# A change to a kernel

A Trainium2 kernel in raw Bass for eight cores. Each change is traced through the code before it is run; then its result is given, and at the end why.

## The inputs

The reference program's inputs, by name, type and shape, before any split over the cores:

~~~text
L0_attn_a_x: float32 [2, 2048, 256]
L0_attn_a_wq: float32 [256, 48]
L0_attn_a_wk: float32 [256, 48]
L0_attn_a_wv: float32 [256, 256]
L0_attn_a_wo: float32 [256, 256]
L0_attn_a_head_dirs: float32 [16, 3]
L0_attn_a_scale: float32 [1]
L0_attn_b_w_qkv: float32 [768, 256]
L0_attn_b_b_qkv: float32 [768]
L0_attn_b_w_out: float32 [256, 256]
L0_attn_b_b_out: float32 [256]
L0_ffn_router_w: float32 [256, 8]
L0_ffn_router_b: float32 [8]
L0_ffn_expert_w: float32 [8, 256, 256]
L0_ffn_expert_b: float32 [8, 256]
~~~

## The kernel

This version passes the check below. Parts that the changes do not touch are left out, as marked.

~~~python
from contextlib import ExitStack
import numpy as np
import concourse.bass as bass
from concourse import mybir
F32 = mybir.dt.float32
BF16 = mybir.dt.bfloat16
ALU = mybir.AluOpType
ACT = mybir.ActivationFunctionType
AX = mybir.AxisListType.X
ds = bass.ds
P = 128
N_CORES = 8
B, T, C, H = 2, 2048, 256, 16
HD = C // H
KC = C // P
NT = T // P
CH = 4
NCH = NT // CH
CW = CH * P
NE = 8
CORES_PER_BATCH = N_CORES // B
OWN = T // CORES_PER_BATCH
OWN_TILES = OWN // P
CHUNK_STEPS = 3
LN_EPS = 1e-5
MASKED = -1e30
BANK = 512
A_TERMS = [(0, 0), (0, 1), (0, 2), (1, 0), (1, 1), (2, 0)]
A_D = 4
A_ROWS = A_D * len(A_TERMS)
A_K = A_ROWS + 3
LAG = 3
RING1, RING2 = 3, 3
TURN_OUT_AT, TURN_MAX_AT = 2, 6
NORMALISE_AT = 14
CLIP = 1.0 - 1e-7
POWER = -3.2
# ... lines 38 to 43 stand in the diff
        self.eng, self.sem, self.base, self.n = eng, sem, base, 0
    def __call__(self, ins):
        self.n += 1
        ins.then_inc(self.sem, 1)
        self.eng.wait_ge(self.sem, self.base + self.n)
def hybrid_kernel(nc, io):
    with ExitStack() as whole:
        def sb(name, shape, dt=F32, ctx=whole):
            return ctx.enter_context(nc.sbuf_tensor(name, shape, dt))
        def ps(name, shape, dt=F32, ctx=whole):
            return ctx.enter_context(nc.psum_tensor(name, shape, dt))
        VO = sb("VO", [P, H, NT, HD])
        STATS = sb("STATS", [P, 2, NT])
        MEAN, RS = STATS[:, 0, :], STATS[:, 1, :]
        identf = sb("identf", [P, P])
        X = sb("X", [P, NT, C])
        own_out = X[:, CH:CH + OWN_TILES, :]
        parts_a = {s: nc.dram_tensor(f"parts_a_{s}", [H, len(A_TERMS), A_D, T], BF16).ap() for s in "qk"}
        parts_b = {s: nc.dram_tensor(f"parts_b_{s}", [H, 3, HD, T], BF16).ap() for s in "qk"}
        def stats_scratch(name, ctx):
            return (sb(name + "_moments", [P, CH, 6], ctx=ctx), sb(name + "_meanvar", [P, CH, 2], ctx=ctx),
                    sb(name + "_wait_word", [P, 1], ctx=ctx))
        def chunk_stats(link, n, scratch):
            moments, meanvar, word = scratch
            nc.vector.memset(word[:], 0.0)
            for t in range(CH):
                last = nc.vector.bn_stats(moments[:, t, :], X[:, ds(n * CH + t, 1), :].rearrange("p a n -> p (a n)"))
            link(last)
            nc.vector.memset(word[:], 0.0)
            for t in range(CH):
                last = nc.vector.bn_aggr(meanvar[:, t, :], moments[:, t, :])
            link(last)
            nc.vector.tensor_scalar(MEAN[:, ds(n * CH, CH)], meanvar[:, :, 0], 1.0, None, ALU.mult)
            link(nc.vector.tensor_scalar(RS[:, ds(n * CH, CH)], meanvar[:, :, 1], LN_EPS, None, ALU.add))
        def normalise_tile(out, tile):
            return nc.vector.tensor_scalar(out, X[:, ds(tile, 1), :].rearrange("p a n -> p (a n)"),
                                           MEAN[:, ds(tile, 1)], RS[:, ds(tile, 1)], ALU.subtract, ALU.mult)
        def rstd_stage(name):
            with ExitStack() as ctx:
                rooted = ctx.enter_context(nc.semaphore(name + "_rooted"))
                with nc.Block() as block:
                    @block.scalar
                    def _(act):
                        nc.scalar.activation(RS[:], RS[:], ACT.Sqrt).then_inc(rooted, 1)
                    @block.vector
                    def _(dve):
                        dve.wait_ge(rooted, 1)
                        nc.vector.reciprocal(RS[:], RS[:])
        def load_stage():
            with ExitStack() as ctx:
                st = stats_scratch("ld", ctx)
                x_in = [ctx.enter_context(nc.semaphore(f"x_in{c}")) for c in range(NCH)]
                consts_in = ctx.enter_context(nc.semaphore("consts_in"))
                steps = ctx.enter_context(nc.semaphore("ld_steps"))
                with nc.Block() as block:
                    @block.sync
                    def _(sp):
                        for c in range(NCH):
                            sp.dma_start(X[:, c * CH:(c + 1) * CH, :],
                                         io["x"][c * CW:(c + 1) * CW].rearrange("(t p) c -> p t c", p=P)).then_inc(x_in[c], 16)
                        sp.dma_start(identf[:], io["ident"]).then_inc(consts_in, 16)
                        sp.wait_ge(consts_in, 16)
                    @block.vector
                    def _(dve):
                        for c in range(NCH):
                            dve.wait_ge(x_in[c], 16)
                            chunk_stats(Linked(dve, steps, c * CHUNK_STEPS), c, st)
        def project_a_stage():
            with ExitStack() as ctx:
                def sem(name):
                    return ctx.enter_context(nc.semaphore("pa_" + name))
                wqk = sb("pa_wqk", [P, KC, 112], ctx=ctx)
                wv = sb("pa_wv", [P, KC, C], ctx=ctx)
                spread = sb("pa_spread", [112, P], ctx=ctx)
                qscale = sb("pa_qscale", [P, 1], ctx=ctx)
                xn = sb("pa_xn", [P, CH, C], ctx=ctx)
                xnT = [sb(f"pa_xnT{i}", [P, KC, CW], ctx=ctx) for i in range(2)]
                qk3 = sb("pa_qk3", [112, CW], ctx=ctx)
# ... lines 122 to 223 left out
        def attention_a_stage():
            units1 = [(i, c, min(c + BANK, (i + 1) * P)) for i in range(NT) for c in range(0, (i + 1) * P, BANK)]
            units2 = [(i, max(i * P, c), c + BANK) for i in range(NT) for c in range(0, T, BANK) if c + BANK > i * P]
            n1, n2 = len(units1), len(units2)
            pt_bufs = 4
            with ExitStack() as ctx:
                def sem(name):
                    return ctx.enter_context(nc.semaphore("aa_" + name))
# ... lines 232 to 236 left out
                vst = [sb(f"aa_vst{i}", [P, NT, 32], ctx=ctx) for i in range(2)]
# ... lines 238 to 240 left out
                pmax = sb("aa_pmax", [P, CH, NT], ctx=ctx)
                negmax = sb("aa_negmax", [P, NT], ctx=ctx)
                mrest = sb("aa_mrest", [P, NT], ctx=ctx)
                mparts = sb("aa_mparts", [P, P], BF16, ctx=ctx)
                zeros = sb("aa_zeros", [P, NT], ctx=ctx)
                word = sb("aa_word", [P, 1], ctx=ctx)
                mrow = sb("aa_mrow", [3 * NT, P], BF16, ctx=ctx)
# ... lines 248 to 274 left out
                with nc.Block() as block:
# ... lines 276 to 310 left out
                    def _(dve):
                        link = Linked(dve, clear_steps)
                        for stack in q1 + k1:
                            nc.vector.memset(stack[:].bitcast(mybir.dt.uint32), 0)
                        for v in vst:
                            link(nc.vector.memset(v[:], 0.0))
                            nc.vector.memset(v[:, :, HD], 1.0)
# ... lines 318 to 323 left out
                        def normalise(head):
                            dve.wait_ge(u_turned, head + 1)
                            nc.vector.reciprocal(rsum[:], u_view[:, :, :, HD]).then_inc(summed, 1)
                            dve.wait_ge(summed, head + 1)
                            nc.vector.tensor_tensor(head_out(head), u_view[:, :, :, 0:HD],
                                                    rsum[:].unsqueeze(3).broadcast_to([P, CH, CH, HD]),
                                                    ALU.mult).then_inc(normalised, 1)
                        def maxima(head, before=None):
# ... lines 332 to 342 left out
                            steps(nc.vector.tensor_scalar(negmax[:], pmax[:, 0, :], -1.0, None, ALU.mult))
# ... lines 344 to 354 left out
                    def _(pool):
# ... lines 356 to 363 left out
                        def copy_values(head, par):
                            src = VO[:, ds(head, 1), :, :].rearrange("p a t d -> p (a t) d")
                            nc.gpsimd.tensor_copy(vst[par][:, :, 0:HD], src).then_inc(v_copied, 1)
                        def split_max(head):
                            pool.wait_ge(max_steps, head * max_links + max_links)
                            pool.wait_ge(m_turned, head)
                            high, mid, low = (mparts[:, i * NT:(i + 1) * NT] for i in range(3))
# ... lines 371 to 379 left out
                        def step(s, par, half):
                            if has_head(s, 1):
                                if not at_first(s):
                                    pool.wait_ge(pv_done, s * NT)
# ... lines 384 to 389 left out
                    def _(act):
                        def copy_acc(head):
                            act.wait_ge(pv_done, head * NT + NT)
                            act.wait_ge(u_turned, head)
                            nc.scalar.activation(u[:], acc[:], ACT.Copy).then_inc(acc_copied, 1)
                        def copy_max_row(head):
                            act.wait_ge(m_turned, head + 1)
                            act.wait_ge(m_in, head * 16)
                            nc.scalar.activation(mrow[:], psM[0:3 * NT, :], ACT.Copy).then_inc(m_row, 1)
                        copy_max_row(0)
                        def step(s, par, half):
                            for n, (i, c0, c1) in enumerate(units2):
# ... lines 402 to 406 left out
                                if not (at_first(s) and i < pt_bufs):
                                    act.wait_ge(pv_done, s * NT + (i + 1 - pt_bufs))
# ... lines 409 to 414 left out
                    def _(pe):
# ... lines 416 to 423 left out
                        def scores1(head, par, n):
                            i, c0, c1 = units1[n]
                            number = head * n1 + n
                            if number >= RING1:
                                pe.wait_ge(taken1, number - RING1 + 1)
                            out = ps1[number % RING1][:, 0:c1 - c0]
                            mask = (out[:, c1 - c0 - P:], 0) if c1 == (i + 1) * P else None
                            masked(out, q1[par][:, i * P:(i + 1) * P], k1[par][:, c0:c1], mask).then_inc(ready1, 1)
                        def scores2(head, par, n):
                            i, c0, c1 = units2[n]
                            number = head * n2 + n
                            if number >= RING2:
                                pe.wait_ge(exped, number - RING2 + 1)
                            out = ps2[number % RING2][:, c0 - (c1 - BANK):]
                            mask = (out[:, 0:P], 1) if c0 == i * P else None
                            masked(out, k2[par][:, i * P:(i + 1) * P], q2[par][:, c0:c1], mask).then_inc(ready2, 1)
                        def product(head, par, i):
# ... lines 441 to 445 left out
                            for j in range(CH):
                                mm = times_values(acc, j, vst[par][:, i, :], pt[i % pt_bufs][:], i, (i == 0, i == NT - CH + j))
# ... lines 448 to 463 left out
                        def step(s, par, half):
# ... lines 465 to 467 left out
                            for m, (i, c0, c1) in enumerate(units2):
                                columns += c1 - c0
                                share = n1 * columns // sum(b - a for _, a, b in units2) if has_head(s, 2) else 0
# ... lines 471 to 491 left out
                            for i in range(NT - LAG, NT):
# ... lines 493 to 496 left out
        def out_project_stage(name, w_name, b_name, load_next, n_chunks):
            with ExitStack() as ctx:
                def sem(n):
                    return ctx.enter_context(nc.semaphore(f"{name}_{n}"))
# ... lines 501 to 511 left out
                with nc.Block() as block:
# ... lines 513 to 557 left out
                    def _(dve):
# ... lines 559 to 564 left out
                        def back(c):
                            link = Linked(dve, stat_steps, c * (CHUNK_STEPS + (1 if b_name else 0)))
                            x_chunk = X[:, c * CH:(c + 1) * CH, :]
                            if b_name:
                                link(nc.vector.tensor_tensor(x_chunk, x_chunk, bias[:].unsqueeze(1).broadcast_to([P, CH, C]), ALU.add))
# ... lines 570 to 572 left out
                            chunk_stats(link, c, st)
# ... lines 574 to 594 left out
        def ffn_stage(name, weights, n_chunks, stats_after):
            ew, eb, rw, rb, countdown, w_in = weights
            HALF = NE // 2
            with ExitStack() as ctx:
                def sem(n):
                    return ctx.enter_context(nc.semaphore(f"{name}_{n}"))
# ... lines 601 to 628 left out
                with nc.Block() as block:
                    @block.scalar
                    def _(act):
# ... lines 632 to 634 left out
                        def chunk(n, par, more):
# ... lines 636 to 639 left out
                            if more:
# ... lines 641 to 645 left out
                    def _(pe):
# ... lines 647 to 663 left out
                        def chunk(n, par, more):
# ... lines 665 to 681 left out
                            for u in range(3, units):
                                if u == 5 and more:
# ... lines 684 to 689 left out
                    def _(dve):
# ... lines 691 to 695 left out
                        def route(n):
                            link = Linked(dve, router_steps, n * router_links)
                            dve.wait_ge(logits_ready, n + 1)
                            link(nc.vector.tensor_tensor(logit[:], psL, over_tokens(rb[:]), ALU.add))
                            link(nc.vector.tensor_reduce(top[:], logit[:], AX, ALU.max))
                            nc.vector.tensor_tensor(logit[:], logit[:], over_experts(top[:]), ALU.subtract).then_inc(shifted, 1)
                            dve.wait_ge(exped, n + 1)
                            link(nc.vector.tensor_reduce(total[:], prob[:], AX, ALU.add))
                            link(nc.vector.reciprocal(total[:], total[:]))
                            link(nc.vector.tensor_tensor(prob[:], prob[:], over_experts(total[:]), ALU.mult))
                            link(nc.vector.tensor_reduce(top[:], prob[:], AX, ALU.max))
                            link(nc.vector.tensor_tensor(hit[:], prob[:], over_experts(top[:]), ALU.is_equal))
                            link(nc.vector.tensor_tensor(hit[:], hit[:], over_tokens(countdown[:]), ALU.mult))
                            link(nc.vector.tensor_reduce(top[:], hit[:], AX, ALU.max))
                            link(nc.vector.tensor_tensor(hit[:], hit[:], over_experts(top[:]), ALU.is_equal))
                            nc.vector.tensor_tensor(gate[:], hit[:], prob[:], ALU.mult).then_inc(gated, 1)
                            dve.wait_ge(gated, n + 1)
                        def chunk(n, more):
                            route(n)
                            link = Linked(dve, x_steps, n * x_links)
                            for u in range(units):
                                t, half = u // 2, u % 2
                                if u == 2:
                                    dve.wait_ge(bias_ready, n + 1)
                                    x_chunk = X[:, ds(n * CH, CH), :]
                                    link(nc.vector.tensor_tensor(x_chunk, psB[:], x_chunk, ALU.add))
                                dve.wait_ge(e_ready, n * units + (u + 1))
                                x_tile = X[:, ds(n * CH + t, 1), :].rearrange("p a n -> p (a n)")
                                for e in range(HALF):
                                    g = half * HALF + e
                                    link(nc.vector.scalar_tensor_tensor(x_tile, psE[u % 2][:, e, :], gate[:, t, g:g + 1],
                                                                        x_tile, ALU.mult, ALU.add))
                                if u == 3 and more:
                                    normalise(n + 1)
                            if stats_after:
                                chunk_stats(link, n, st)
# ... lines 732 to 734 left out
        def project_b_stage():
            with ExitStack() as ctx:
                def sem(name):
                    return ctx.enter_context(nc.semaphore("pb_" + name))
# ... lines 739 to 761 left out
                with nc.Block() as block:
# ... lines 763 to 824 left out
                                        last = nc.tensor.matmul(psV[:, t, :], xnT[:, k, t * P:(t + 1) * P], w[:, k, 2 * C:3 * C],
                                                                start=(k == 0), stop=(k == KC - 1))
                                last.then_inc(v_ready, 1)
                            else:
                                turn_units(back, back % 2)
                        def turn_units(n, par):
                            pe.wait_ge(unit_ready, n + 1)
                            pe.wait_ge(rested, n)
                            for blk in range(HB):
                                for t in range(CH):
                                    last = nc.tensor.transpose(psR[:, blk, t * P:(t + 1) * P], qk[par][:, t, blk * P:(blk + 1) * P], identf[:])
                            last.then_inc(unit_turned, 1)
                        batches(pe, beside)
                    @block.vector
                    def _(dve):
                        dve.wait_ge(w_in, 32)
                        def beside(front, back):
                            if front is not None:
                                n = front
                                dve.wait_ge(turned, n)
                                for t in range(CH):
                                    normalise_tile(xn[:, t, :], n * CH + t).then_inc(normed, 1)
                            if back is not None:
                                m = back
                                unit_vectors(m, qk[back % 2])
                            if front is not None:
                                dve.wait_ge(unit_turned, max(front - 1, 0))
                                for t in range(CH):
                                    dve.wait_ge(qk_ready, n * CH + (t + 1))
                                    nc.vector.tensor_tensor(qk[front % 2][:, t, :], psQK[t % 2][:], bias[:, 0:2 * C], ALU.add).then_inc(qk_taken, 1)
                            if back is not None:
                                dve.wait_ge(high, m + 1)
                                dve.wait_ge(low, m)
                                nc.vector.tensor_tensor(rest[:], psR[:], part[0][:], ALU.subtract).then_inc(rested, 1)
                            if front is not None:
                                dve.wait_ge(v_ready, n + 1)
                                for t in range(CH):
                                    dst = VO[:, :, front * CH + t, :]
                                    nc.vector.tensor_tensor(dst, psV[:, t, :].rearrange("p (h d) -> p h d", h=H),
                                                            bias[:, 2 * C:].rearrange("p (h d) -> p h d", h=H), ALU.add).then_inc(v_taken, 1)
                        def unit_vectors(n, qk):
                            link = Linked(dve, norm_steps, n * 2)
                            dve.wait_ge(squared, n + 1)
                            dve.wait_ge(unit_ready, n)
                            nc.vector.tensor_reduce(norm[:], square[:].rearrange("p t (h d) -> p (t h) d", d=HD), AX, ALU.add).then_inc(summed, 1)
                            dve.wait_ge(rooted, n + 1)
                            link(nc.vector.tensor_scalar(norm[:], norm[:], 1e-12, None, ALU.max))
                            link(nc.vector.reciprocal(norm[:], norm[:]))
                            qk_heads = qk[:].rearrange("p t (h d) -> p (t h) d", d=HD)
                            nc.vector.tensor_tensor(qk_heads, qk_heads, norm[:].unsqueeze(2).broadcast_to([P, CH * 2 * H, HD]),
                                                    ALU.mult).then_inc(unit_ready, 1)
                        batches(dve, beside)
        def attention_b_stage():
            UNIT = 2 * BANK
            per_tile, per_pair = T // UNIT, 2 * T // UNIT
            n_units = NT * per_tile
            q_runs = [(0, 3), (1, 2), (2, 1)]
            k_runs = [3, 2, 1]
            K1 = HD * sum(terms for _, terms in q_runs)
            K2 = K1 + 1
            bank_parts = [(tile, c) for tile in BY_PE for c in range(0, T, BANK)]
            runs = [tiles for p in range(PAIRS) for tiles in [[i for i in (2 * p, 2 * p + 1) if i not in BY_PE]] if tiles]
            run_of = {i: r for r, tiles in enumerate(runs) for i in tiles}
            run_after = {p: [r for r, tiles in enumerate(runs) if tiles[0] // 2 == p] for p in range(PAIRS)}
            n_runs, n_bank_parts = len(runs), len(bank_parts)
            with ExitStack() as ctx:
                def sem(name):
                    return ctx.enter_context(nc.semaphore("ab_" + name))
                f = sb("ab_f", [P, NT, T], ctx=ctx)
                spare = [X[:, NT // 2 + CH * i:NT // 2 + CH * (i + 1), :].rearrange("p t c -> p (t c)").bitcast(BF16) for i in range(2)]
                qs = [sb("ab_qs", [P, T], BF16, ctx=ctx)[:], spare[0]]
                ks = [sb("ab_ks", [P, T], BF16, ctx=ctx)[:], spare[1]]
                neg = sb("ab_neg", [P, NT, T], mybir.dt.uint8, ctx=ctx)
                two = sb("ab_two", [P, P], mybir.dt.uint8, ctx=ctx)
                minus_one = sb("ab_minus_one", [P, P], BF16, ctx=ctx)
                per_right = sb("ab_per_right", [P, P], ctx=ctx)
                vst = sb("ab_vst", [P, NT, 32], ctx=ctx)
                u = sb("ab_u", [P, P], ctx=ctx)
                least = sb("ab_least", [P, OWN_TILES], ctx=ctx)
                rsum = sb("ab_rsum", [P, OWN_TILES], ctx=ctx)
                psC = [ps(f"ab_psC{i}", [P, UNIT], ctx=ctx) for i in range(PSC)]
                psX = ps("ab_psX", [P, BANK], ctx=ctx)
                sums = ps("ab_sums", [P, 4, P], ctx=ctx)
                acc, psT = sums[:, 0, :], sums[:, 1, :]
                ncol, rcol = sums[:, 2, 0:NT], sums[:, 3, 0:NT]
                u_view = psT.rearrange("p (j e) -> p j e", j=OWN_TILES)
                two8 = two[:].bitcast(mybir.dt.float8e4)
# ... lines 912 to 918 stand in the diff
                logged, part_logged = sem("logged"), sem("part_logged")
                f_ready = sem("f_ready")
                scale_steps, scaled, pv_done = sem("scale_steps"), sem("scaled"), sem("pv_done")
                acc_copied, u_turned, out_steps = sem("acc_copied"), sem("u_turned"), sem("out_steps")
# ... lines 923 to 928 stand in the diff
                    return f[:, first:last + 1, :].rearrange("p a t -> p (a t)")
                with nc.Block() as block:
                    @block.sync
                    def _(sp):
                        def load(head):
                            row = 0
                            for part, terms in q_runs:
                                src = parts_b["q"][head:head + 1, part].broadcast_to([terms, HD, T])
                                sp.dma_start(qs[head % 2][row:row + terms * HD, :], src).then_inc(stacks_in[head % 2], 16)
                                row += terms * HD
                            row = 0
                            for terms in k_runs:
                                src = parts_b["k"][head:head + 1, 0:terms].rearrange("a e d t -> (a e d) t")
                                sp.dma_start(ks[head % 2][row:row + terms * HD, :], src).then_inc(stacks_in[head % 2], 16)
                                row += terms * HD
                        sp.wait_ge(cleared, 2)
                        load(0)
                        load(1)
                        for h in range(2, H):
                            sp.wait_ge(c_ready, number(h - 1, "cosines", 0))
                            load(h)
                    @block.tensor
                    def _(pe):
                        def unit(head, kind, n):
                            if number(head, kind, n) >= PSC:
                                before = n - PSC if n >= PSC else max(m for m in range(n_units) if m % PSC == n) - n_units
                                pe.wait_ge(c_taken, number(head, kind, before) + 1)
                            out = psC[n % PSC]
                            i, q0 = n // per_tile, n % per_tile * UNIT
                            rows = K1 if kind == "cosines" else K2
                            for c in range(0, UNIT, BANK):
                                last = nc.tensor.matmul(out[:, c:c + BANK], ks[head % 2][0:rows, i * P:(i + 1) * P],
                                                        qs[head % 2][0:rows, q0 + c:q0 + c + BANK], start=True, stop=kind == "cosines")
                            if kind == "numerators":
                                for c in range(0, UNIT, BANK):
                                    last = nc.tensor.matmul(out[:, c:c + BANK], two8, neg8[:, i, q0 + c:q0 + c + BANK],
                                                            start=False, stop=True)
                            last.then_inc(c_ready, 1)
                        def cosines(head, p, some=range(per_pair)):
                            if p == 0:
                                pe.wait_ge(stacks_in[head % 2], (head // 2 + 1) * n_loads)
# ... lines 970 to 976 stand in the diff
                            if k >= n_bank_parts:
                                return
                            i, c = bank_parts[k]
                            pe.wait_ge(arctaned, head * PAIRS + i // 2 + 1)
                            pe.wait_ge(part_logged, head * n_bank_parts + k)
                            nc.tensor.matmul(psX[:], per_right[:], f[:, i, c:c + BANK], start=True, stop=False)
                            nc.tensor.matmul(psX[:], minus_one[:], neg8[:, i, c:c + BANK], start=False,
                                             stop=True).then_inc(part_ready, 1)
                        def products(head, p):
                            if p == 0:
                                pe.wait_ge(acc_copied, head)
                            pe.wait_ge(scaled, head * PAIRS + p + 1)
                            for i in (2 * p, 2 * p + 1):
                                for j in range(OWN_TILES):
                                    last = nc.tensor.matmul(sums[32 * j:32 * j + 32, 0, :], vst[:, i, :], f[:, i, j * P:(j + 1) * P],
                                                            start=(i == 0), stop=(i == NT - 1), skip_group_check=True)
                            last.then_inc(pv_done, 1)
                        for p in range(PAIRS):
# ... lines 995 to 1012 stand in the diff
                    @block.vector
                    def _(dve):
                        nc.vector.memset(vst[:], 0.0).then_inc(cleared, 1)
                        dve.wait_ge(cleared, 1)
                        nc.vector.memset(vst[:, :, HD + 1], 1.0)
                        for stack in ks:
                            nc.vector.memset(stack[K1:K1 + 32, :], -1.0)
                        for stack in qs:
                            nc.vector.memset(stack[K1:K1 + 32, :], 1.0)
                        nc.vector.tensor_scalar(minus_one[:], identf[:], -1.0, None, ALU.mult)
                        nc.vector.tensor_scalar(per_right[:], identf[:], 2.0 / float(np.pi), None, ALU.mult)
                        nc.vector.tensor_scalar(two[:], identf[:], TWO8, None, ALU.mult).then_inc(cleared, 1)
                        def clip_cosines(head, p):
                            if head > 0:
                                dve.wait_ge(pv_done, (head - 1) * PAIRS + p + 1)
                            for n in range(p * per_pair, (p + 1) * per_pair):
                                dve.wait_ge(c_ready, number(head, "cosines", n) + 1)
                                nc.vector.tensor_scalar(place_of(n), psC[n % PSC][:], CLIP, -CLIP, ALU.min, ALU.max).then_inc(c_taken, 1)
# ... lines 1031 to 1037 stand in the diff
                                dve.wait_ge(c_ready, number(head, "numerators", n) + 1)
                                nc.vector.tensor_tensor(place_of(n), psC[n % PSC][:], place_of(n), ALU.mult).then_inc(c_taken, 1)
                        def half_angles(head, run):
                            first, last = runs[run][0], runs[run][-1]
                            dve.wait_ge(arctaned, head * PAIRS + first // 2 + 1)
                            tiles = f[:, first:last + 1, :]
                            nc.vector.scalar_tensor_tensor(tiles, neg[:, first:last + 1, :], float(np.pi) / 2 / ONE8, tiles,
                                                           ALU.mult, ALU.subtract).then_inc(halved, 1)
                        def scale_values(head, p):
                            tiles = slice(2 * p, 2 * p + 2)
                            link = Linked(dve, scale_steps, (head * PAIRS + p) * scale_links)
                            dve.wait_ge(f_ready, head * NT + 2 * p + 2)
                            link(nc.vector.reciprocal(rcol[:, tiles], ncol[:, tiles]))
                            link(nc.vector.tensor_copy(vst[:, tiles, HD], rcol[:, tiles]))
                            nc.vector.tensor_tensor(vst[:, tiles, 0:HD], VO[:, head, tiles, :],
                                                    rcol[:, tiles].unsqueeze(2).broadcast_to([P, 2, HD]), ALU.mult).then_inc(scaled, 1)
                        def copy_sums(head):
                            dve.wait_ge(pv_done, (head + 1) * PAIRS)
                            dve.wait_ge(u_turned, head)
                            nc.vector.tensor_copy(u[:], acc).then_inc(acc_copied, 1)
                        def normalise(head):
                            link = Linked(dve, out_steps, head * out_links)
                            dve.wait_ge(u_turned, head + 1)
                            link(nc.vector.tensor_scalar(least[:], u_view[:, :, HD + 1], 1e-12, None, ALU.mult))
                            link(nc.vector.tensor_tensor(rsum[:], u_view[:, :, HD], least[:], ALU.max))
                            link(nc.vector.reciprocal(rsum[:], rsum[:]))
                            link(nc.vector.tensor_tensor(own_out[:, :, head * HD:(head + 1) * HD], u_view[:, :, 0:HD],
                                                         rsum[:].unsqueeze(2).broadcast_to([P, OWN_TILES, HD]), ALU.mult))
                        for p in range(PAIRS):
                            clip_cosines(0, p)
                            pair_signs(0, p)
                        for h in range(H):
                            more = h + 1 < H
                            for p in range(PAIRS):
                                tangents(h, p)
                                if p == 0 and h > 0:
                                    normalise(h - 1)
                            for run in range(n_runs):
                                half_angles(h, run)
# ... lines 1077 to 1085 stand in the diff
                        normalise(H - 1)
                    @block.gpsimd
# ... lines 1088 to 1094 stand in the diff
                    def _(act):
                        def root_pair(head, p):
                            pair = flat(2 * p, 2 * p + 1)
# ... lines 1098 to 1104 stand in the diff
                        def log_run(head, run):
                            tiles = flat(runs[run][0], runs[run][-1])
                            act.wait_ge(halved, head * n_runs + run + 1)
                            nc.scalar.activation(tiles, tiles, ACT.Ln, bias=1.0, scale=2.0).then_inc(logged, 1)
                        def log_part(head, k):
                            if k >= n_bank_parts:
                                return
                            i, c = bank_parts[k]
                            act.wait_ge(part_ready, head * n_bank_parts + k + 1)
                            nc.scalar.activation(f[:, i, c:c + BANK], psX[:], ACT.Ln, bias=1.0,
                                                 scale=-float(np.pi)).then_inc(part_logged, 1)
                        def power(head, i):
                            if i in BY_PE:
                                act.wait_ge(part_logged, head * n_bank_parts + (BY_PE.index(i) + 1) * T // BANK)
                            else:
                                act.wait_ge(logged, head * n_runs + run_of[i] + 1)
                            nc.scalar.activation(f[:, i, :], f[:, i, :], ACT.Exp, scale=POWER,
                                                 accum_out=ncol[:, i:i + 1]).then_inc(f_ready, 1)
                        for h in range(H):
                            for p in range(PAIRS):
                                root_pair(h, p)
                            for p in range(PAIRS):
                                act.wait_ge(c_taken, number(h, "numerators", (p + 1) * per_pair))
                                nc.scalar.activation(flat(2 * p, 2 * p + 1), flat(2 * p, 2 * p + 1), ACT.Arctan).then_inc(arctaned, 1)
                            nc.scalar.preload_act_table_set("natural_log_exp_and_others")
                            for run in run_after[0]:
                                log_run(h, run)
                            log_part(h, 0)
                            for p in range(PAIRS):
                                power(h, 2 * p)
                                log_part(h, 3 * p + 1)
                                if p == PAIRS - 1:
                                    log_part(h, 3 * p + 2)
                                power(h, 2 * p + 1)
                                if p < PAIRS - 1:
                                    log_part(h, 3 * p + 2)
                                    for run in run_after[p + 1]:
                                        log_run(h, run)
                                    log_part(h, 3 * p + 3)
        def own_first_stage():
            with ExitStack() as ctx:
                kept = sb("of_kept", [P, CH, C], ctx=ctx)
                kept_stats = sb("of_kept_stats", [P, 2, CH], ctx=ctx)
                own = sb("of_own", [P, NCH], mybir.dt.int32, ctx=ctx)
                own_in = ctx.enter_context(nc.semaphore("of_own_in"))
                steps = ctx.enter_context(nc.semaphore("of_steps"))
                with nc.Block() as block:
                    @block.sync
                    def _(sp):
                        sp.dma_start(own[:], io["own"]).then_inc(own_in, 16)
                    @block.vector
                    def _(dve):
                        def chunk(c):
                            return X[:, c * CH:(c + 1) * CH, :].rearrange("p t n -> p (t n)"), STATS[:, :, c * CH:(c + 1) * CH]
                        first, first_stats = chunk(0)
                        link = Linked(dve, steps)
                        nc.vector.tensor_copy(kept_stats[:], first_stats)
                        link(nc.vector.tensor_copy(kept[:].rearrange("p t n -> p (t n)"), first))
                        dve.wait_ge(own_in, 16)
                        for c in range(1, NCH):
                            rows, stats = chunk(c)
                            mine = own[:, c:c + 1]
                            nc.vector.copy_predicated(first_stats, mine.unsqueeze(2).broadcast_to([P, 2, CH]), stats)
                            link(nc.vector.copy_predicated(first, mine.broadcast_to([P, CW * C // P]), rows))
                            nc.vector.copy_predicated(stats, mine.unsqueeze(2).broadcast_to([P, 2, CH]), kept_stats[:])
                            link(nc.vector.copy_predicated(rows, mine.broadcast_to([P, CW * C // P]), kept[:].rearrange("p t n -> p (t n)")))
        def out_project_and_ffn(out_name, w_name, b_name, ln_name, ffn_name, n_chunks, stats_after):
            with ExitStack() as ctx:
                weights, load = ffn_weights(ffn_name, ctx)
                out_project_stage(out_name, w_name, b_name, load, n_chunks)
                rstd_stage(ln_name)
                ffn_stage(ffn_name, weights, n_chunks, stats_after)
        load_stage()
        rstd_stage("ln1")
        project_a_stage()
        attention_a_stage()
        out_project_and_ffn("oa", "wo", None, "ln2", "f1", NCH, True)
# ... lines 1182 to 1222 left out
    for core in range(N_CORES):
# ... lines 1224 to 1241 left out
~~~

## The check

Each version is built for the chip and then run in the instruction-level simulator with its race detector on. The run must end, and the outputs must be finite and agree with the reference within bounds. A version can fail by a data race, a semaphore race, a deadlock, NaN or inf, wrong values, a read of memory that it has not written, or a refusal by the build. The simulator fills memory that was never written with NaN and refuses most reads of bytes that still belong to an earlier tile. The race detector takes semaphore waits and drains, with what follows from them, as order. Queue order serves between TensorE's matmuls and transposes, except in the row-tile case below; on another engine it does not order a compute instruction's write after an earlier compute instruction's read, whatever the distance. It also counts as data races, when nothing orders them, two engines on one PSUM bank and 32-partition quadrant, reads included; two matmuls from different row tiles of one tiling mode into one bank and quadrant; and two Pool instructions in which different Q7 cores both read or both write the same 16 partitions, the cores being counted from each operand's start partition. A wait on an engine's compute instruction covers its earlier compute instructions. Most reads of SBUF or PSUM bytes last written under another tensor's name are refused, padding included.

## Change 1, to the kernel above

~~~diff
--- before.py
+++ after.py
@@ -38,6 +38,7 @@
 PAIRS = NT // 2
 BY_PE = (5, 7, 9, 11, 13, 15)
 PSC = 3
+POOL_SIGNS = (2, 3, 4, 5, 6)
 ONE8, TWO8 = 0x38, 0x40
 class Linked:
     def __init__(self, eng, sem, base=0):
@@ -912,7 +913,7 @@
                 neg8 = neg[:].bitcast(mybir.dt.float8e4)
                 cleared, stacks_in = sem("cleared"), [sem("stacks_in0"), sem("stacks_in1")]
                 c_ready, c_taken = sem("c_ready"), sem("c_taken")
-                neg_ready = sem("neg_ready")
+                dve_neg_ready, pool_neg_ready = sem("dve_neg_ready"), sem("pool_neg_ready")
                 squared, first_squared = sem("squared"), sem("first_squared")
                 rooted, arctaned = sem("rooted"), sem("arctaned")
                 halved, part_ready = sem("halved"), sem("part_ready")
@@ -923,6 +924,12 @@
                 n_loads, out_links, scale_links = 16 * (len(q_runs) + len(k_runs)), 4, 2
                 def number(head, kind, n):
                     return (2 * head + (kind == "numerators")) * n_units + n
+                def pool_signed(head, p):
+                    return 2 * ((head - 1) * len(POOL_SIGNS) + sum(o <= p for o in POOL_SIGNS))
+                def dve_signed(head, p):
+                    if head == 0:
+                        return 2 * (p + 1)
+                    return 2 * (PAIRS + (head - 1) * (PAIRS - len(POOL_SIGNS)) + sum(o not in POOL_SIGNS for o in range(p + 1)))
                 def place_of(n):
                     return f[:, n // per_tile, n % per_tile * UNIT:(n % per_tile + 1) * UNIT]
                 def flat(first, last):
@@ -970,7 +977,10 @@
                             for m in some:
                                 unit(head, "cosines", p * per_pair + m)
                         def numerators(head, p):
-                            pe.wait_ge(neg_ready, head * NT + 2 * p + 2)
+                            if head > 0 and p in POOL_SIGNS:
+                                pe.wait_ge(pool_neg_ready, pool_signed(head, p))
+                            else:
+                                pe.wait_ge(dve_neg_ready, dve_signed(head, p))
                             for m in range(per_pair):
                                 unit(head, "numerators", p * per_pair + m)
                         def minus_half_angle(head, k):
@@ -995,18 +1005,24 @@
                             cosines(0, p)
                         for h in range(H):
                             more = h + 1 < H
+                            def next_cosines(p, some):
+                                if more and p < PAIRS:
+                                    cosines(h + 1, p, some)
                             for p in range(PAIRS):
                                 numerators(h, p)
                             minus_half_angle(h, 0)
+                            minus_half_angle(h, 1)
+                            next_cosines(0, [0])
+                            minus_half_angle(h, 2)
+                            next_cosines(0, [1, 2])
                             for p in range(PAIRS):
-                                minus_half_angle(h, 3 * p + 1)
-                                if more:
-                                    cosines(h + 1, p, range(PSC))
-                                minus_half_angle(h, 3 * p + 2)
+                                minus_half_angle(h, 3 * p + 3)
                                 products(h, p)
-                                minus_half_angle(h, 3 * p + 3)
-                                if more:
-                                    cosines(h + 1, p, range(PSC, per_pair))
+                                minus_half_angle(h, 3 * p + 4)
+                                next_cosines(p, [3])
+                                next_cosines(p + 1, [0])
+                                minus_half_angle(h, 3 * p + 5)
+                                next_cosines(p + 1, [1, 2])
                             pe.wait_ge(acc_copied, h + 1)
                             pe.wait_ge(out_steps, h * out_links)
                             nc.tensor.transpose(psT, u[:], identf[:]).then_inc(u_turned, 1)
@@ -1031,7 +1047,7 @@
                         def pair_signs(head, p):
                             dve.wait_ge(c_taken, number(head, "cosines", (p + 1) * per_pair))
                             nc.vector.tensor_scalar(neg[:, 2 * p:2 * p + 2, :], f[:, 2 * p:2 * p + 2, :], 0.0, ONE8,
-                                                    ALU.is_lt, ALU.mult).then_inc(neg_ready, 2)
+                                                    ALU.is_lt, ALU.mult).then_inc(dve_neg_ready, 2)
                         def tangents(head, p):
                             dve.wait_ge(rooted, head * PAIRS + p + 1)
                             for n in range(p * per_pair, (p + 1) * per_pair):
@@ -1077,9 +1093,9 @@
                             for p in range(PAIRS):
                                 scale_values(h, p)
                                 if more:
-                                    if p > 0:
-                                        pair_signs(h + 1, p - 1)
                                     clip_cosines(h + 1, p)
+                                    if p not in POOL_SIGNS and p < PAIRS - 1:
+                                        pair_signs(h + 1, p)
                             copy_sums(h)
                             if more:
                                 pair_signs(h + 1, PAIRS - 1)
@@ -1088,7 +1104,12 @@
                     def _(pool):
                         for h in range(1, H):
                             for p in range(PAIRS):
-                                pool.wait_ge(neg_ready, h * NT + 2 * p + 2)
+                                if p in POOL_SIGNS:
+                                    pool.wait_ge(c_taken, number(h, "cosines", (p + 1) * per_pair))
+                                    nc.gpsimd.tensor_scalar(neg[:, 2 * p:2 * p + 2, :], f[:, 2 * p:2 * p + 2, :], 0.0, ONE8,
+                                                            ALU.is_lt, ALU.mult).then_inc(pool_neg_ready, 2)
+                                else:
+                                    pool.wait_ge(dve_neg_ready, dve_signed(h, p))
                                 nc.gpsimd.tensor_tensor(flat(2 * p, 2 * p + 1), flat(2 * p, 2 * p + 1), flat(2 * p, 2 * p + 1),
                                                         ALU.mult).then_inc(squared, 2)
                     @block.scalar
@@ -1098,7 +1119,7 @@
                             if head > 0:
                                 act.wait_ge(squared, (head - 1) * NT + 2 * p + 2)
                             else:
-                                act.wait_ge(neg_ready, 2 * p + 2)
+                                act.wait_ge(dve_neg_ready, dve_signed(0, p))
                                 nc.scalar.activation(pair, pair, ACT.Square).then_inc(first_squared, 1)
                                 act.wait_ge(first_squared, p + 1)
                             nc.scalar.activation(pair, pair, ACT.Abs_reciprocal_sqrt, bias=1.0, scale=-1.0).then_inc(rooted, 1)
~~~

### Trace

1. The hunks in order.
- Constants: `POOL_SIGNS = (2, 3, 4, 5, 6)`.
- Semaphores: `neg_ready` becomes `dve_neg_ready` and `pool_neg_ready`.
- Helpers: `pool_signed` and `dve_signed` give the wait values.
- `numerators`: waits on one of the two semaphores.
- PE loop: new order of `minus_half_angle` (psX), `products` (`sums`) and the next head's cosines (psC).
- `pair_signs`: increments `dve_neg_ready`.
- DVE loop: signs for pairs 0 and 1 inside the loop, pair 7 after `copy_sums`.
- Pool: a new `tensor_scalar` reads `f` and writes `neg` for pairs 2 to 6 of heads 1 and up.
- ACT: `root_pair` of head 0 waits on `dve_neg_ready`.

2. Sign counts. Head 0: DVE signs 8 pairs by 2, so `dve_signed(0, 7)` = 16. Head 1: DVE signs pairs 0, 1 and 7, giving 18, 20, 22; `dve_signed(1, 0)` = 2*(8+0+1) = 18 and `dve_signed(1, 7)` = 22. Head 15 ends at 2*(8+42+3) = 106. `pool_signed(1, 2)` = 2 and `pool_signed(1, 6)` = 10; head 2 starts at 12. Each semaphore has one incrementing engine. The counts agree.

3. psC ring. `per_tile` = 2, `per_pair` = 4, `n_units` = 32. The next head's units are issued as 0; 1, 2; then for p = 0: 3, 4; 5, 6; and at p = 7 only 31. Order is preserved. Units 0, 1, 2 wait for units 30, 31, 29 of the numerators, which the DVE tangents take before `scale_values`. Unit 3 waits for unit 0 to be clipped; `clip_cosines(h+1, 0)` waits for `pv_done` from `products(h, 0)`, issued earlier. No cycle appears here.

4. psX chain. `n_bank_parts` = 6*4 = 24. PE issues k = 0, 1, 2, then 3p+3, 3p+4, 3p+5, with 24 to 26 returning. `minus_half_angle(h, 1)` waits for `log_part` 0, which ACT does before any power. k = 2 needs `log_part` 1, after `power(h, 0)`; k = 3 needs `log_part` 2, after `power(h, 1)`. `products(h, 0)` needs `scaled`, which needs powers 0 and 1. k = 4 needs `log_part` 3, whose input k = 3 already precedes it. At the end, k = 23 comes in trip p = 6 and `power(15)` wants 24 logged. No deadlock over these waits.

5. The move of `minus_half_angle(h, 3 * p + 3)` in front of `products(h, p)` needs a look at PSUM. `sums` is `[P, 4, P]` fp32, 4*128*4 = 2048 bytes. With psC at 3*4096 bytes and psX at 2048, the total is 16 KiB, so `sums` is exactly one bank. It holds `acc` (PE writes), `psT`, `ncol` (ACT's `accum_out`) and `rcol` (DVE). The Trainium skill's PSUM page says any two engines on one bank and quadrant collide, reads and disjoint columns included, so all these accesses need order.

6. Question: is `power(h, 2)` ordered against `scale_values(h, 0)` and `products(h, 0)`? In the old order, ACT runs `power(0)`, `log_part(1)`, `power(1)`, `log_part(2)`, log runs, `log_part(3)`, `power(2)`. `log_part(3)` waits for `part_ready`, incremented by the matmul k = 3, which PE issued after `products(h, 0)`. That product waits for `scaled`, so `power(2)` came after both the DVE work and the product. This was the order that kept the bank to one engine.

7. In the new order k = 3 is issued before `products(h, 0)`. `part_ready` for k = 3 then depends only on `arctaned` and `part_logged`, both from ACT, and on earlier PE work: numerators and next-head units 0 to 2, which wait for clips, signs, tangents and `stacks_in`. After it, ACT may run `power(2)`, whose own wait is `logged`, with `halved` given by DVE before `scale_values`. Nothing on this path includes `scaled` of pair 0 or its `pv_done`.

8. Other direction: does something hold DVE or PE until `power(2)` is over? `scale_values(h, 0)` waits `f_ready` >= h*16+2, met by powers 0 and 1. Its `reciprocal(rcol, ncol)`, the copy from `rcol` and the `tensor_tensor` reading `rcol` need nothing of `power(2)`. `products(h, 0)` waits for `scaled` and starts `acc` in quadrants 0 to 3. Hence ACT's write of `ncol[:, 2:3]`, DVE's accesses to `rcol`/`ncol` and PE's writes of `acc` share bank and quadrants with no order. This holds already at head 0, pair 0.

9. Middle and last trips. For p = 3, k = 12 precedes `products(h, 3)`, so `power(8)` is free of it. `power(9)` follows `log_part(13)`, and k = 13 is after `products(h, 3)`, so only the even tile is exposed. For p = 6, k = 21 precedes `products(h, 6)` and `power(14)` is exposed. Pair 7 has no following power in the head. Seven pairs per head carry the gap.

10. Pool's new instruction. `nc.gpsimd.tensor_scalar(neg..., f[:, 2 * p:2 * p + 2, :] ...)` reads `f`, and the next Pool instruction, `tensor_tensor(flat(...), flat(...), flat(...))`, writes those same bytes. Between them no `pool.wait_ge(pool_neg_ready, ...)` stands; only the else branch waits. The check says queue order outside TensorE does not order a write after an earlier read. From head 1, pair 2, this is a second unordered pair. Operands are SBUF, so GpSimd may touch them.

11. Overwrite of `neg` by Pool: pair 2 of head h+1 waits for `c_taken` of its clips, which follow `pv_done` of `products(h, 2)`. That product follows k = 0 to 9, and tile 5 uses k = 0 to 3. Pair 6 needs k up to 19, and k = 21 precedes `products(h, 6)`. DVE's half angles precede the clips. This closes.

12. Weighing: semaphore counts and ring progress hold, so no deadlock is expected. The earliest fault is the bank that ACT, DVE and PE share at head 0, pair 0, where the moved matmul removed the only ordering path; the unordered Pool read and in-place square follow at head 1. Both are unordered; the bank conflict is a data race, independent of schedule for a detector that uses waits. The forecast is a data race, met first on the `sums` bank.

Verdict before the run: it fails with a data race (chance of passing: 3 in 100).

### Result

The version failed with a data race.

~~~text
PsumBankConflict: PSUM bank conflict (core 0): Activation WRITE(ab_sums) and the earlier DVE WRITE(ab_sums) both use PSUM bank 7, partitions 0-31, and nothing orders them: the earlier instruction is DVE instruction #1316 and engine Activation is only synchronized with DVE instructions through #1309.
Prior Instruction I-17749 : DVE Reciprocal wait:S[ab_f_ready]>=2 out=[dt.float32@ab_sums_set+384:[[512, 128], [1, 2]]] in=[dt.float32@ab_sums_set+256:[[512, 128], [1, 2]]]  update:S[ab_scale_steps]++1
Current Instruction I-21583 : ACT Activation wait:S[ab_logged]>=2 out=[dt.float32@ab_f_set+4096:[[32768, 128], [1, 2048]], dt.float32@ab_sums_set+258:[[512, 128], [1, 1]]] in=[dt.float32@ab_f_set+4096:[[32768, 128], [1, 2048]], 0, -3.2, 0] func=ActivationFunctionType.Exp  update:S[ab_f_ready]++1
~~~

## Trying a fix

Step 7 found it: Activation I-21583 is `power(0, 2)`, writing `ncol` at ab_sums+258. DVE #1316, `reciprocal` of pair 0, writes `rcol` at +384; ACT's order stops at #1309. `products(h, p)` must precede matmul 3p+3. Step 10's Pool read also gets a wait.

~~~diff
--- before.py
+++ after.py
@@ -1017,6 +1017,6 @@
                             next_cosines(0, [1, 2])
                             for p in range(PAIRS):
+                                products(h, p)
                                 minus_half_angle(h, 3 * p + 3)
-                                products(h, p)
                                 minus_half_angle(h, 3 * p + 4)
                                 next_cosines(p, [3])
@@ -1109,4 +1109,5 @@
                                     nc.gpsimd.tensor_scalar(neg[:, 2 * p:2 * p + 2, :], f[:, 2 * p:2 * p + 2, :], 0.0, ONE8,
                                                             ALU.is_lt, ALU.mult).then_inc(pool_neg_ready, 2)
+                                    pool.wait_ge(pool_neg_ready, pool_signed(h, p))
                                 else:
                                     pool.wait_ge(dve_neg_ready, dve_signed(h, p))
~~~

`power(h, 2p+2)` again follows `log_part(3p+3)`, its matmul, `products(h, p)` and `scaled`. `products(h, p)` needs logs only through 3p+1, or 23 at p = 7, all fed by matmuls issued earlier, so no cycle forms. The Pool wait equals the count just incremented, 2 for head 1, pair 2. Left over is a fault in unprinted lines or in the new Pool instruction, never reached before. Chance of passing: 90 in 100.

The patched version passed the check.

The pass confirms that the order in ACT, DVE and PE now suffices; the patched version was not run on a chip. The swap cures the bank conflict and gives up one psX matmul issued ahead of `products`. "must precede" is too strong: an ACT wait on `pv_done` before the next even `power` would also order them. The check's rule asks for the Pool wait or an explicit drain, since the in-place square writes bytes that the Pool instruction before it reads.

## Why change 1 failed

The deciding rule, stated by the check and by the Trainium skill's PSUM page, is one engine at a time per bank and quadrant, disjoint columns included. Before the change the next pair's even power was held back because the log part ahead of it in ACT's queue needed a psX matmul issued after `products`. On a chip, that page says, overlapping accesses raise `PSUM_COLLISION`, mostly drop colliding ScalarE and VectorE writes, unless they collide only with a read, and mostly corrupt colliding reads.

The trace in hindsight. The forecast before the run was right, by the true cause. Step 7 decided it.

Step 8's "with no order" is too wide. DVE and PE are ordered, since `products` waits for `scaled`; only ACT's write is loose against both.

Step 10 follows from the check's rule that, outside TensorE, queue order does not order a write after an earlier read. The runs do not show that race: the failing run stopped at head 0, and the patched version has a wait there. On a chip the pair is probably harmless without the wait: both Pool instructions start at partition 0, so each Q7 core overwrites only partitions that it read itself, and the Trainium skill's GPSIMD page has a core begin the next instruction after its own share.

The other counts hold: 106 signs, 24 parts, seven exposed pairs. The pass of the patched version, which leaves the sign counts and the psC order as they were, supports steps 2 and 3.

To carry over. When TensorE work is reordered, list which other engines' PSUM accesses were ordered only by passing through the moved matmul, and check every bank that two of them share, even at different columns.
